# A change to a kernel

A Trainium2 kernel in raw Bass. Each change is traced through the code before it is run; then its result is given, and at the end why.

## The inputs

The reference program's inputs, by name, type and shape:

~~~text
x: float32 [8, 256, 256]
ctx_1024: float32 [8, 256, 256]
mask_BxSxS2_ff1: float32 [8, 256, 256]
mask_BxS2_ff1: float32 [8, 256]
L0_xattn_W_k: float32 [256, 256]
L0_xattn_b_k: float32 [256]
L0_xattn_W_o: float32 [256, 256]
L0_xattn_b_o: float32 [256]
L0_ffn_ln_scale: float32 [256]
L0_ffn_ln_bias: float32 [256]
L0_ffn_gate_w: float32 [8, 256]
L0_ffn_Wg: float32 [8, 256, 512]
L0_ffn_Wu: float32 [8, 256, 512]
L0_ffn_Wd: float32 [8, 512, 256]
L0_ffn_sWg: float32 [256, 512]
L0_ffn_sWu: float32 [256, 512]
L0_ffn_sWd: float32 [512, 256]
~~~

## The kernel

This version passes the check below. Parts that the changes do not touch are left out, as marked.

~~~python
from contextlib import ExitStack
import concourse.bass as bass
from concourse import mybir
from concourse.alu_op_type import AluOpType as ALU
ACT = mybir.ActivationFunctionType
AX = mybir.AxisListType
F32 = mybir.dt.float32
F16 = mybir.dt.float16
BF16 = mybir.dt.bfloat16
I32 = mybir.dt.int32
U32 = mybir.dt.uint32
P = 128
B, S, D = 8, 256, 256
QT = S // P
DC = D // P
T = B * QT
N = B * S
E, TOP_K = 8, 2
I = 512
IC = I // P
CH = D * I // P
ET = N * TOP_K // P + E - 1
ROW = D + 2
LN_EPS = 1e-5
EPS = 1e-5
# ... lines 26 to 33 stand in the diff
        eng.wait_ge(sem, count)
def alone(eng, passed):
    eng.sem_inc(passed, 1)
def xattn_moe_kernel(nc, x, ctx_kd, ctx_dk, cell_mask, seq_mask, wk_t, wo_t, b_o, cols, experts, dispatch, out):
    with ExitStack() as stack:
        def sb(name, shape, dt=F32):
            return stack.enter_context(nc.sbuf_tensor(name, shape, dt))
        def sem(name):
            return stack.enter_context(nc.semaphore(name))
        bank = [stack.enter_context(nc.psum_tensor(f"bank{i}", [P, 512], F32)) for i in range(8)]
# ... lines 44 to 52 left out
        gate_hi = sb("gate_hi", [P, DC, E], F16)
        gate_lo = sb("gate_lo", [P, DC, E], F16)
        ident = sb("ident", [P, P])
        ones_b = sb("ones_b", [P, P], BF16)
        before = sb("before", [P, P], BF16)
        desc = sb("desc", [P, E, T])
        tile_no = sb("tile_no", [1, ET, E], BF16)
        tiny = sb("tiny", [P, 1])
        x1 = sb("x1", [P, T, D])
        rows = sb("rows", [P, T, ROW])
        xt_hi = sb("xt_hi", [P, T, DC, P], F16)
        xt_lo = sb("xt_lo", [P, T, DC, P], F16)
        mv3 = sb("mv3", [P, T, 2])
# ... lines 66 to 73 left out
        xln, x_t, k_t, p, p_t, a_t, xf = [two(slot[i]) for i in range(8, 15)]
# ... lines 75 to 101 left out
        def by_tile(ap):
            return ap.rearrange("p e t -> p t e")
        logit, eq, one1, one2, tmp, expo, cols_incl, offs, zero_first = [et(i) for i in range(9)]
        both = sb("both", [P, E, T], BF16)
        small = sb("small", [P, 12, T])
        ve3, r03, r23, rs3, nm3, m1, mx, m2, z, e2, w1, w2 = [small[:, i, :] for i in range(12)]
        sg_c = sb("sg_c", [P, 2, E])
        n_e = sb("n_e", [P, 4, E])
        n_int = sb("n_int", [P, 2, E], I32)
        posf = sb("posf", [P, T])
        pos = [sb(f"pos{i}", [P, T], U32) for i in range(2)]
        te_cmp = slot[13][0:1, 0:ET * E].rearrange("p (i e) -> p i e", e=E)
        te_f = slot[13][0:1, 320:320 + 2 * ET].rearrange("p (a i) -> p a i", a=2)
        te = sb("te", [1, ET], I32)
# ... lines 116 to 127 left out
        consts_made = sem("consts_made")
# ... lines 129 to 139 left out
        rinv_ready, x1_ready = sem("rinv_ready"), sem("x1_ready")
        stats_ready, mv_ready, ve_ready, ln_ready, r0_ready, nt_ready = (
            sem("stats_ready"), sem("mv_ready"), sem("ve_ready"), sem("ln_ready"), sem("r0_ready"), sem("nt_ready"))
        dve_passed, pool_passed = sem("dve_passed"), sem("pool_passed")
        row_ready, mvx_ready = sem("row_ready"), sem("mvx_ready")
        xf_ready, st3_ready, mv3_ready, txf_done, xhi_ready, xlo_ready, lg_done = (
            sem("xf_ready"), sem("st3_ready"), sem("mv3_ready"), sem("txf_done"), sem("xhi_ready"),
            sem("xlo_ready"), sem("lg_done"))
        whi_ready, wlo_ready = sem("whi_ready"), sem("wlo_ready")
        route = sem("route")
        d_ready, expo_ready, ve3_ready, r03_ready, both_ready, cum_done, pos_ready = (
            sem("d_ready"), sem("expo_ready"), sem("ve3_ready"), sem("r03_ready"), sem("both_ready"),
            sem("cum_done"), sem("pos_ready"))
        w_ready = sem("w_ready")
# ... lines 154 to 168 left out
        def _(sp):
            def load_x(b, q):
                at_least(sp, xln_ready, b - 1)
                at_least(sp, xb_ready, b - 1)
                sp.dma_start(x_in[q], ix(x_v, b)).then_inc(x_loaded[q], 16)
            def load_dk(b, q):
                at_least(sp, k_done, b - 1)
                sp.dma_start(c_dk[q], ix(dk_v, b)).then_inc(dk_loaded[q], 16)
            def load_kd(b, q):
                at_least(sp, a_done, b - 1)
                sp.dma_start(c_kd[q], ix(kd_v, b)).then_inc(kd_loaded[q], 16)
            def load_mask(b, q):
                at_least(sp, logm_ready, b - 1)
                sp.dma_start(cm[q], ix(cm_v, b)).then_inc(cm_loaded[q], 16)
            def load_seq(b):
                at_least(sp, seqm_ready, b)
                sp.dma_start(sm[:, :], seq_mask[bass.ds(b, 1), :].to_broadcast([P, S])).then_inc(sm_loaded, 16)
            def load_chunk(c, q):
                at_least(sp, wlo_ready, c - 1)
                sp.dma_start(stage[q][:, :], experts[bass.ds(c, 1)].rearrange("o p d -> (o p) d")
                             ).then_inc(w_loaded[q], 16)
            load_x(0, 0)
            load_dk(0, 0)
            sp.dma_start(wk[:, :, :], wk_t.rearrange("(c p) q -> p c q", p=P)).then_inc(wk_in, 16)
            load_mask(0, 0)
            load_seq(0)
            sp.dma_start(col[:, :, :], cols).then_inc(cols_in, 16)
            sp.dma_start(bo[:, :], b_o.to_broadcast([P, D])).then_inc(cols_in, 16)
# ... lines 197 to 201 left out
            sp.dma_start(wo[:, :, :], wo_t.rearrange("(c p) o -> p c o", p=P)).then_inc(wo_in, 16)
            load_chunk(1, 1)
            load_kd(1, 1)
            sp.wait_ge(consts_made, 3)
            sp.dma_start(out_v[T], rows[:, T - 1, 0:D]).then_inc(pads_written, 16)
            def pad(b):
                sp.dma_start(disp_v[bass.ds(b * PADS, PADS)].rearrange("i p r -> p i r"),
                             pad_row.rearrange("p (o r) -> p o r", o=1).to_broadcast([P, PADS, ROW])
                             ).then_inc(pads_written, 16)
            def loads(b, q):
                if not isinstance(b, int) or b + 2 < B:
                    load_x(b + 2, q)
# ... lines 214 to 225 stand in the diff
                b = sp.snap(turn * 2 + 2)
                loads(b, 0)
# ... lines 228 to 253 stand in the diff
            load_rows(1, 1)
            for s in (T - 2, T - 1):
                store_shared(s, s % 2)
            load_rows(2, 2)
            load_rows(3, 3)
            with sp.Fori(0, (ET - 3 - 4) // 4) as turn:
                i = sp.snap(turn * 4 + 4)
# ... lines 261 to 265 left out
        def _(pool):
            pool.sem_inc(row_ready, 1)
            pool.memset(tiny[:, :], TINY).then_inc(consts_made, 1)
            pool.memset(pad_row, 0.0).then_inc(tri_zero, 1)
            pool.wait_ge(tri_zero, 1)
            pool.iota(rows[:, T - 1, D + 1:D + 2].bitcast(I32), pattern=[[1, 1]], base=N, channel_multiplier=1
                      ).then_inc(consts_made, 1)
            pool.memset(ident[:, :], 0.0).then_inc(tri_zero, 1)
            pool.wait_ge(tri_zero, 2)
            pool.affine_select(out=ident[:, :], in_=ident[:, :], compare_op=ALU.not_equal, fill=1.0, base=0,
                               pattern=[[-1, P]], channel_multiplier=1).then_inc(consts_made, 1)
# ... lines 277 to 281 left out
            def keep_row(c):
                pool.wait_ge(xf_ready, c + 1)
                pool.tensor_copy(rows[:, bass.ds(c * QT, QT), 0:D], xf).then_inc(row_ready, 1)
            def masks(b, q):
                pool.wait_ge(logm_made, b + 1)
                alone(pool, pool_passed)
                pool.tensor_scalar(cm[q], cm[q], 0.0, MASKED, ALU.is_le, ALU.mult).then_inc(pen_ready, 1)
                pool.wait_ge(seqm_ready, b + 1)
                pool.wait_ge(pen_ready, b + 1)
                pool.tensor_tensor(log_m[:, :, :], log_m[:, :, :], cm[q], ALU.add).then_inc(pen_added, 1)
# ... lines 292 to 297 left out
            pool.memset(ones, 1.0).then_inc(consts_made, 1)
            pool.memset(ones_b[:, :], 1.0).then_inc(consts_made, 1)
            pool.memset(before[:, :], 1.0).then_inc(tri_zero, 1)
            pool.wait_ge(tri_zero, 3)
            pool.affine_select(out=before[:, :], in_=before[:, :], compare_op=ALU.is_gt, fill=0.0, base=0,
                               pattern=[[1, P]], channel_multiplier=-1).then_inc(consts_made, 1)
            residual(1, 1)
            masks(0, 0)
            pool.iota(desc[:, :, :], pattern=[[-1, E], [0, T]], base=E, channel_multiplier=0,
                      allow_small_or_imprecise_dtypes=True).then_inc(consts_made, 1)
            pool.iota(tile_no[:, :, :], pattern=[[1, ET], [0, E]], base=0, channel_multiplier=0,
                      allow_small_or_imprecise_dtypes=True).then_inc(consts_made, 1)
# ... lines 310 to 352 left out
            pool.wait_ge(added, 16 * ET)
        @block.scalar
        def _(act):
            act.preload_act_table_set("natural_log_exp_and_others")
            def split_hi(c, q):
                act.wait_ge(w_loaded[q], 8 * (c - q) + 16)
                act.activation(w_hi[:, bass.ds(c * CH, CH)], stage[q][:, :], ACT.Copy, scale=SW
                               ).then_inc(whi_ready, 1)
            def rough_rstd(n, a, z_):
                act.wait_ge(ve_ready, n)
                act.activation(r0[:, a:z_], ve[:, a:z_], ACT.Ln).then_inc(ln_ready, 1)
                act.wait_ge(ln_ready, n)
                act.activation(r0[:, a:z_], r0[:, a:z_], ACT.Exp, scale=-0.5).then_inc(r0_ready, 1)
# ... lines 366 to 376 left out
            def x_out(b):
                act.wait_ge(tx_done, b + 1)
                act.activation(x_t, two(bank[0][:, :]), ACT.Copy).then_inc(xt_ready, 1)
            def p_out(c):
                act.wait_ge(tp_done, c + 1)
                act.activation(p_t, two(bank[3][:, :]), ACT.Copy).then_inc(pt_ready, 1)
            def a_out(c):
                act.wait_ge(a_done, c + 1)
                act.activation(a_t, two(bank[4][:, :]), ACT.Copy).then_inc(at_ready, 1)
            def xf_hi(c):
                act.wait_ge(txf_done, c + 1)
                act.activation(xt_hi[:, bass.ds(c * QT, QT), :, :],
                               bank[6][:, :].rearrange("p (t c q) -> p t c q", t=QT, c=DC), ACT.Copy, scale=SX
                               ).then_inc(xhi_ready, 1)
            def logs(b, q):
# ... lines 392 to 396 left out
                act.activation(sm_log[:, :], sm[:, :], ACT.Ln, bias=tiny[:, :]).then_inc(logm_made, 1)
            act.wait_ge(consts_made, 3)
            rough_rstd(1, 2, 4)
            act.wait_ge(cols_in, 32)
            def step(b, q):
                reg = not isinstance(b, int)
                if reg or 3 <= b:
                    xf_hi(b - 3)
                if reg or b < B:
                    logs(b, q)
# ... lines 407 to 416 stand in the diff
                    k_out(b)
                if reg or 1 <= b <= B:
# ... lines 419 to 440 stand in the diff
                act.activation(g_act, bank[2 * q][:, :], ACT.Silu, scale=1.0 / (SX * SW)).then_inc(act_ready, 1)
            def h_out(n):
                act.wait_ge(th_done, n + 1)
                at_least(act, d_done, n)
                act.activation(h_hi, bank[4][:, :], ACT.Copy).then_inc(hhi_ready, 1)
            def xe_out(i, q):
                act.wait_ge(tg_done, i + 1)
                act.activation(xe_hi[q], bank[6][:, 0:D].rearrange("p (c t) -> p c t", c=DC), ACT.Copy, scale=SX
                               ).then_inc(ghi_ready, 1)
            def y_out(n, r):
                act.wait_ge(d_done, n + 1)
# ... lines 452 to 474 stand in the diff
                    xe_out(i + 1, (k + 1) % 2)
                silu(i + T, k % 2)
                if y_too:
                    y_out(i + T - 1, (k + 3) % 4)
            expert(0, 0, y_too=False)
# ... lines 480 to 492 left out
        def _(dve):
            def split_lo(c, q):
                dve.wait_ge(whi_ready, c + 1)
                dve.scalar_tensor_tensor(w_lo[:, bass.ds(c * CH, CH)], stage[q][:, :], SW,
                                         w_hi[:, bass.ds(c * CH, CH)], ALU.mult, ALU.subtract
                                         ).then_inc(wlo_ready, 1)
            def seq_penalty(b):
                dve.wait_ge(logm_made, b + 1)
                dve.tensor_scalar(sm[:, :], sm[:, :], 0.0, MASKED, ALU.is_le, ALU.mult).then_inc(smp_ready, 1)
                dve.wait_ge(smp_ready, b + 1)
                dve.tensor_tensor(sm_log[:, :], sm_log[:, :], sm[:, :], ALU.add).then_inc(seqm_ready, 1)
            def add_mask_and_max(c):
# ... lines 505 to 507 left out
                dve.tensor_tensor(p, two(bank[2][:, :]), log_m[:, :, :], ALU.add).then_inc(s_masked, 1)
                dve.wait_ge(s_masked, c + 1)
                dve.tensor_reduce(nmax[:, :], p, AX.X, ALU.max, negate=True).then_inc(max_ready, 1)
            def norms(n, c, q1, b, q, meanwhile=None):
# ... lines 512 to 517 left out
                if c is not None:
                    dve.wait_ge(p_ready, c + 1)
                    dve.reciprocal(rinv[:, :], sums[q1][:, :]).then_inc(rinv_ready, 1)
# ... lines 521 to 528 left out
                    i.then_inc(x1_ready, 1)
# ... lines 530 to 561 left out
            def newton(r, v, t2, res, chain, base):
                dve.tensor_tensor(t2, r, r, ALU.mult).then_inc(chain, 1)
                dve.wait_ge(chain, base + 1)
                dve.scalar_tensor_tensor(t2, t2, -0.5, v, ALU.mult, ALU.mult).then_inc(chain, 1)
                dve.wait_ge(chain, base + 2)
                dve.scalar_tensor_tensor(res, t2, 1.5, r, ALU.add, ALU.mult).then_inc(chain, 1)
                dve.wait_ge(chain, base + 3)
            def xf_stats(c):
                dve.wait_ge(xf_ready, c + 1)
                alone(dve, dve_passed)
                for t in range(QT):
                    i = dve.bn_stats(stats3[:, t, :], xf[:, t, :])
                i.then_inc(st3_ready, 1)
                dve.wait_ge(st3_ready, c + 1)
                alone(dve, dve_passed)
                for t in range(QT):
                    i = dve.bn_aggr(mv_xf[:, t, :], stats3[:, t, :])
                i.then_inc(mvx_ready, 1)
                dve.wait_ge(mvx_ready, c + 1)
                dve.tensor_copy(mv3[:, bass.ds(c * QT, QT), :], mv_xf[:, :, :]).then_inc(mv3_ready, 1)
            def xf_lo(c):
                dve.wait_ge(xhi_ready, c + 1)
                dve.scalar_tensor_tensor(xt_lo[:, bass.ds(c * QT, QT), :, :].rearrange("p t c q -> p (t c q)"),
                                         bank[6][:, :], SX,
                                         xt_hi[:, bass.ds(c * QT, QT), :, :].rearrange("p t c q -> p (t c q)"),
                                         ALU.mult, ALU.subtract).then_inc(xlo_ready, 1)
# ... lines 588 to 594 left out
            dve.tensor_scalar(gate_hi[:, :, :], gate_bias[:, :, 0:E], SG, None, ALU.mult).then_inc(gates_made, 1)
            dve.wait_ge(gates_made, 2)
            dve.scalar_tensor_tensor(gate_lo[:, :, :], gate_bias[:, :, 0:E], SG, gate_hi[:, :, :],
                                     ALU.mult, ALU.subtract).then_inc(gates_made, 1)
            def step(b, q):
                reg = not isinstance(b, int)
                if reg or 1 <= b <= B:
                    add_mask_and_max(b - 1)
                if reg or 3 <= b:
                    xf_lo(b - 3)
                if reg or b < B + 2:
                    def meanwhile():
                        if reg or b < B:
                            seq_penalty(b)
                    norms(b + 2, b - 2 if reg or b >= 2 else None, q, b + 1 if reg or b + 1 < B else None, 1 - q,
                          meanwhile)
# ... lines 611 to 620 stand in the diff
                            ).then_inc(gb_copied, 1)
            step(2, 0)
            with dve.Fori(0, (B - 1 - 3) // 2) as turn:
# ... lines 624 to 703 stand in the diff
                at_least(dve, th_done, n)
                if row is not None:
                    dve.tensor_copy(tok[:, row:row + 1], xg[row][:, D + 1:D + 2].bitcast(U32))
                dve.scalar_tensor_tensor(h, bank[2 * q + 1][:, :], scalar, g_act, ALU.mult, ALU.mult
                                         ).then_inc(h_ready, 1)
            def h_low(n):
                dve.wait_ge(hhi_ready, n + 1)
                dve.tensor_tensor(h_lo, bank[4][:, :], h_hi, ALU.subtract).then_inc(hlo_ready, 1)
            def xe_low(i, q):
                dve.wait_ge(ghi_ready, i + 1)
                dve.scalar_tensor_tensor(xe_lo[q], bank[6][:, 0:D].rearrange("p (c t) -> p c t", c=DC), SX, xe_hi[q],
                                         ALU.mult, ALU.subtract).then_inc(glo_ready, 1)
            def y_shared(s, q):
                dve.wait_ge(d_done, s + 1)
                at_least(dve, shared_stored[q], 8 * (s - q))
# ... lines 719 to 724 stand in the diff
                dve.wait_ge(rows_sent[0], 16 * T)
                dve.tensor_scalar(rows[:, :, D], w2, SH / (SX * SW), None, ALU.mult).then_inc(w_ready, 1)
            def shared(s, q):
# ... lines 728 to 752 stand in the diff
                    xe_low(i + 1, (k + 1) % 2)
                at_least(dve, added, 16 * (i - 3))
                h_mul(i + T, k % 2, xg[k][:, D:D + 1], k)
            expert(0, 0)
            y_shared(T - 1, 1)
# ... lines 758 to 767 left out
        def _(pe):
            pe.wait_ge(consts_made, 3)
            def transposes(dst, src):
                for c in range(2):
                    for t in range(2):
                        i = pe.transpose(dst[:, c, t * P:(t + 1) * P], src[:, t, c * P:(c + 1) * P], ident[:, :])
                return i
            def products(dst, lhs, rhs):
                for m in range(2):
                    for c in range(2):
# ... lines 778 to 807 stand in the diff
                    products(two(bank[1][:, :]), wk, c_dk[q]).then_inc(k_done, 1)
                if s2:
                    pe.wait_ge(p_ready, b)
                    at_least(pe, pt_ready, b - 1)
                    transposes(two(bank[3][:, :]), p).then_inc(tp_done, 1)
                if s1:
                    pe.wait_ge(xln_ready, b + 1)
                    at_least(pe, xt_ready, b)
                    transposes(two(bank[0][:, :]), xln).then_inc(tx_done, 1)
                if s2:
                    pe.wait_ge(pt_ready, b)
                    pe.wait_ge(kd_loaded[1 - q], 8 * (b - 1 - (1 - q)) + 16)
                    at_least(pe, at_ready, b - 1)
                    products(two(bank[4][:, :]), c_kd[1 - q], p_t).then_inc(a_done, 1)
                if s1:
                    pe.wait_ge(xt_ready, b + 1)
                    pe.wait_ge(kt_ready, b + 1)
                    at_least(pe, s_masked, b)
                    products(two(bank[2][:, :]), x_t, k_t).then_inc(s_done, 1)
            pe.wait_ge(wk_in, 16)
            step(0, 0)
            pe.wait_ge(consts_made, 4)
            pe.wait_ge(gates_made, 3)
            for c in range(DC):
                i = pe.matmul(bank[7][:, P:P + 2 * E], ones, gate_bias[:, c, :], start=(c == 0), stop=(c == DC - 1))
            i.then_inc(gb_summed, 1)
            step(1, 1)
            pe.wait_ge(wo_in, 16)
            step(2, 0)
            pe.wait_ge(gb_copied, 1)
            with pe.Fori(0, (B - 1 - 3) // 2) as turn:
# ... lines 839 to 846 stand in the diff
                    for m, (a, part) in enumerate(((a_hi, 0), (a_hi, 1), (a_lo, 0))):
                        i = pe.matmul(dst, a, w[:, part, :], start=(j == 0 and m == 0), stop=(j == n - 1 and m == 2))
                i.then_inc(last, 1)
            def gate_up(n, q, xh, xl, w, between):
                at_least(pe, act_ready, n - 1)
                three(bank[2 * q][:, :], [(xh(c), xl(c), w[:, :, c * I:(c + 1) * I]) for c in range(DC)], g_done)
# ... lines 853 to 856 left out
            def h_trans(n):
                pe.wait_ge(h_ready, n + 1)
                at_least(pe, hlo_ready, n)
                for j in range(IC):
                    i = pe.transpose(bank[4][:, j * P:(j + 1) * P], h[:, j * P:(j + 1) * P], ident[:, :])
                i.then_inc(th_done, 1)
# ... lines 863 to 868 left out
            def down(n, w):
                pe.wait_ge(hlo_ready, n + 1)
                at_least(pe, y_ready, n)
                three(bank[5][:, 0:D],
                      [(h_hi[:, j * P:(j + 1) * P], h_lo[:, j * P:(j + 1) * P],
                        w[:, :, 2 * CH + j * D:2 * CH + (j + 1) * D])
                       for j in range(IC)], d_done)
            w_shared = w_parts[:, :, 0:3 * CH]
            def shared(s, q, between):
                gate_up(s, q,
                        lambda c: xt_hi[:, bass.ds(s, 1), c, :].rearrange("p o q -> p (o q)"),
                        lambda c: xt_lo[:, bass.ds(s, 1), c, :].rearrange("p o q -> p (o q)"), w_shared, between)
            def count_rows():
                pe.wait_ge(both_ready, 1)
                pe.wait_ge(consts_made, 6)
# ... lines 884 to 899 stand in the diff
            shared(T - 1, 1, last_between)
            down(T - 2, w_shared)
            pe.wait_ge(pos_ready, 1)
            pe.wait_ge(wlo_ready, 3 * (E + 1))
            def weights(i):
                off = pe.value_load(te[0:1, bass.ds(i, 1)], min_val=3 * CH, max_val=3 * E * CH)
# ... lines 906 to 929 left out
def kernel(**inputs):
# ... lines 931 to 939 left out
    gate, up, down = (_np.concatenate([f[pre + "s" + n][None], f[pre + n]]) for n in ("Wg", "Wu", "Wd"))
# ... lines 941 to 964 left out
~~~

## The check

Each version is built for the chip and then run in the instruction-level simulator with its race detector on. The run must end, and the outputs must be finite and agree with the reference within bounds. A version can fail by a data race, a semaphore race, a deadlock, NaN or inf, wrong values, a read of memory that it has not written, or a refusal by the build. The simulator fills memory that was never written with NaN and refuses most reads of bytes that still belong to an earlier tile.

## Change 1, to the kernel above

~~~diff
--- before.py
+++ after.py
@@ -26,8 +26,9 @@
 TINY = 2.0 ** -64
 MASKED = -1e30
 SX, SW, SG, SH = 2.0 ** 8, 2.0 ** 6, 2.0 ** 8, 4.0
-CHUNKS_A = 9
-FIRST_CHUNKS = 2
+CHUNKS_A = 8
+FIRST_CHUNKS = 3
+ROUTED = 7
 PADS = -(-ET // B)
 def at_least(eng, sem, count):
     if not (isinstance(count, int) and count <= 0):
@@ -214,12 +215,13 @@
                 if not isinstance(b, int) or 1 <= b < B - 1:
                     load_dk(b + 1, 1 - q)
                     load_mask(b + 1, 1 - q)
-                load_chunk(b + FIRST_CHUNKS, q)
+                load_chunk(b + FIRST_CHUNKS, 1 - q)
                 if not isinstance(b, int) or b + 1 < B:
                     load_seq(b + 1)
                 if not isinstance(b, int) or 1 <= b < B - 1:
                     load_kd(b + 1, 1 - q)
                 pad(b)
+            load_chunk(2, 0)
             loads(0, 0)
             loads(1, 1)
             with sp.Fori(0, (B - 2 - 2) // 2) as turn:
@@ -228,26 +230,26 @@
                 loads(b + 1, 1)
             loads(B - 2, 0)
             loads(B - 1, 1)
-            load_chunk(B + FIRST_CHUNKS, B % 2)
             def store_shared(s, q):
                 sp.wait_ge(y_ready, s + 1)
                 sp.dma_start(ix(out_v, s), y[q]).then_inc(shared_stored[q], 16)
             c0 = FIRST_CHUNKS + CHUNKS_A
             load_chunk(c0, c0 % 2)
             load_chunk(c0 + 1, (c0 + 1) % 2)
-            load_chunk(c0 + 2, c0 % 2)
-            store_shared(0, 0)
-            with sp.Fori(0, (T - 3 - 1) // 2) as turn:
-                s = sp.snap(turn * 2 + 1)
-                load_chunk(s + c0 + 2, (c0 + 1) % 2)
-                store_shared(s, 1)
-                load_chunk(s + c0 + 3, c0 % 2)
-                store_shared(s + 1, 0)
-            load_chunk(T - 3 + c0 + 2, (c0 + 1) % 2)
+            for s in range(ROUTED - 1):
+                store_shared(s, s % 2)
+            def store_and_load(s, q, c):
+                store_shared(s - 1, 1 - q)
+                load_chunk(c, c0 % 2)
+                load_chunk(c + 1, (c0 + 1) % 2)
+            with sp.Fori(0, (T - 3 - ROUTED) // 2) as turn:
+                for k in range(2):
+                    store_and_load(sp.snap(turn * 2 + ROUTED + k), (ROUTED + k) % 2, sp.snap(turn * 4 + 2 * k + c0 + 2))
+            store_and_load(T - 3, (T - 3) % 2, 3 * (E + 1) - 2)
+            store_shared(T - 3, (T - 3) % 2)
             def load_rows(i, q):
                 at_least(sp, h_ready, i + T - 3)
                 sp.dma_start(xg[q], ix(disp_v, i)).then_inc(xg_loaded[q], 16)
-            store_shared(T - 3, (T - 3) % 2)
             for i in range(2):
                 sp.wait_ge(rows_sent[i], 16 * T)
             load_rows(0, 0)
@@ -407,10 +409,12 @@
                 if reg or 1 <= b <= B:
                     exps(b - 1, 1 - q)
                 if reg or 1 <= b <= CHUNKS_A:
-                    split_hi(b + FIRST_CHUNKS - 1, 1 - q)
+                    split_hi(b + FIRST_CHUNKS - 1, q)
+                if not reg and b == B:
+                    p_out(b - 1)
                 if reg or b < B + 2:
                     rough_rstd(b + 2, 0 if reg or b >= 2 else 2, 4 if reg or b + 1 < B else 2)
-                if reg or 1 <= b <= B:
+                if reg or 1 <= b < B:
                     p_out(b - 1)
                 if reg or b < B:
                     x_out(b)
@@ -419,22 +423,15 @@
                     a_out(b - 1)
             step(0, 0)
             for c in range(FIRST_CHUNKS):
-                split_hi(c, c)
+                split_hi(c, c % 2)
             step(1, 1)
             step(2, 0)
             with act.Fori(0, (B - 1 - 3) // 2) as turn:
                 b = act.snap(turn * 2 + 3)
                 step(b, 1)
                 step(b + 1, 0)
-            for b in range(B - 1, B + 3):
-                step(b, b % 2)
-            act.wait_ge(ve3_ready, 1)
-            act.activation(r03, ve3, ACT.Ln).then_inc(ln_ready, 1)
-            act.wait_ge(ln_ready, B + 4)
-            act.activation(r03, r03, ACT.Exp, scale=-0.5).then_inc(r03_ready, 1)
-            act.wait_ge(d_ready, 1)
-            act.activation(expo, tmp, ACT.Exp).then_inc(expo_ready, 1)
-            act.preload_act_table(ACT.Silu)
+            step(B - 1, (B - 1) % 2)
+            step(B, B % 2)
             def silu(n, q):
                 act.wait_ge(g_done, n + 1)
                 at_least(act, h_ready, n)
@@ -452,23 +449,39 @@
                 at_least(act, added, 16 * (n - T - 3))
                 act.activation(y[r], bank[5][:, 0:D], ACT.Copy, scale=1.0 / (SH * SW)
                                ).then_inc(y_ready, 1)
+            act.preload_act_table(ACT.Silu)
+            silu(0, 0)
+            xf_hi(B - 2)
+            h_out(0)
+            silu(1, 1)
+            act.preload_act_table_set("natural_log_exp_and_others")
+            rough_rstd(B + 3, 0, 2)
+            xf_hi(B - 1)
+            act.wait_ge(ve3_ready, 1)
+            act.activation(r03, ve3, ACT.Ln).then_inc(ln_ready, 1)
+            act.wait_ge(ln_ready, B + 4)
+            act.activation(r03, r03, ACT.Exp, scale=-0.5).then_inc(r03_ready, 1)
+            act.preload_act_table(ACT.Silu)
+            for s in range(2, ROUTED):
+                h_out(s - 1)
+                silu(s, s % 2)
+                if s == ROUTED - 3:
+                    act.preload_act_table_set("natural_log_exp_and_others")
+                    act.wait_ge(d_ready, 1)
+                    act.activation(expo, tmp, ACT.Exp).then_inc(expo_ready, 1)
+                    act.preload_act_table(ACT.Silu)
             c0 = FIRST_CHUNKS + CHUNKS_A
-            silu(0, 0)
-            split_hi(c0, c0 % 2)
-            def shared(s, q):
-                h_out(s - 1)
-                silu(s, q)
-                split_hi(s + c0, (c0 + q) % 2)
-            shared(1, 1)
-            shared(2, 0)
-            with act.Fori(0, (T - 1 - 3) // 2) as turn:
-                s = act.snap(turn * 2 + 3)
-                shared(s, 1)
-                shared(s + 1, 0)
+            with act.Fori(0, (T - 1 - ROUTED) // 2) as turn:
+                for k in range(2):
+                    s = act.snap(turn * 2 + ROUTED + k)
+                    c = act.snap(turn * 4 + 2 * k + c0)
+                    h_out(s - 1)
+                    silu(s, (ROUTED + k) % 2)
+                    split_hi(c, c0 % 2)
+                    split_hi(c + 1, (c0 + 1) % 2)
             h_out(T - 2)
             xe_out(0, 0)
             silu(T - 1, 1)
-            split_hi(T - 1 + c0, (c0 + T - 1) % 2)
             def expert(i, k, more=True, y_too=True):
                 h_out(i + T - 1)
                 if more:
@@ -611,10 +624,10 @@
                 if reg or 2 <= b < B + 2:
                     xf_stats(b - 2)
                 if reg or 1 <= b <= CHUNKS_A:
-                    split_lo(b + FIRST_CHUNKS - 1, 1 - q)
+                    split_lo(b + FIRST_CHUNKS - 1, q)
             step(0, 0)
             for c in range(FIRST_CHUNKS):
-                split_lo(c, c)
+                split_lo(c, c % 2)
             step(1, 1)
             dve.wait_ge(gb_summed, 1)
             dve.tensor_copy(sg_c[:, :, :], bank[7][:, P:P + 2 * E].rearrange("p (a e) -> p a e", a=2)
@@ -624,80 +637,8 @@
                 b = dve.snap(turn * 2 + 3)
                 step(b, 1)
                 step(b + 1, 0)
-            for b in range(B - 1, B + 3):
-                step(b, b % 2)
-            count = [0]
-            def then(i):
-                i.then_inc(route, 1)
-                count[0] += 1
-                dve.wait_ge(route, count[0])
-            def over_experts(ap):
-                return ap.rearrange("p (o t) -> p o t", o=1).to_broadcast([P, E, T])
-            def over_tiles(ap):
-                return ap.rearrange("p (e o) -> p e o", o=1).to_broadcast([P, E, T])
-            dve.wait_ge(mv3_ready, B)
-            dve.tensor_scalar(ve3, mv3[:, :, 1], LN_EPS, None, ALU.add).then_inc(ve3_ready, 1)
-            dve.wait_ge(ve3_ready, 1)
-            dve.wait_ge(r03_ready, 1)
-            newton(r03, ve3, r23, rs3, route, count[0])
-            count[0] += 3
-            dve.scalar_tensor_tensor(nm3, mv3[:, :, 0], -1.0, rs3, ALU.mult, ALU.mult)
-            then(dve.tensor_scalar(r23, rs3, 1.0 / (SX * SG), None, ALU.mult))
-            dve.wait_ge(lg_done, B)
-            dve.tensor_tensor(logit, bank[7][:, 0:P].rearrange("p (t e) -> p e t", e=E), over_experts(r23), ALU.mult)
-            then(dve.tensor_tensor(tmp, over_tiles(sg_c[:, 0, :]), over_experts(nm3), ALU.mult))
-            then(dve.tensor_tensor(logit, logit, tmp, ALU.add))
-            then(dve.tensor_tensor(logit, logit, over_tiles(sg_c[:, 1, :]), ALU.add))
-            then(dve.tensor_reduce(m1, by_tile(logit), AX.X, ALU.max))
-            dve.tensor_tensor(tmp, logit, over_experts(m1), ALU.subtract).then_inc(d_ready, 1)
-            then(dve.tensor_tensor(eq, logit, over_experts(m1), ALU.is_equal))
-            dve.wait_ge(consts_made, 8)
-            then(dve.tensor_tensor(eq, eq, desc[:, :, :], ALU.mult))
-            then(dve.tensor_reduce(mx, by_tile(eq), AX.X, ALU.max))
-            then(dve.tensor_tensor(one1, desc[:, :, :], over_experts(mx), ALU.is_equal))
-            then(dve.scalar_tensor_tensor(logit, one1, -1e30, logit, ALU.mult, ALU.add))
-            then(dve.tensor_reduce(m2, by_tile(logit), AX.X, ALU.max))
-            then(dve.tensor_tensor(eq, logit, over_experts(m2), ALU.is_equal))
-            then(dve.tensor_tensor(eq, eq, desc[:, :, :], ALU.mult))
-            then(dve.tensor_reduce(mx, by_tile(eq), AX.X, ALU.max))
-            then(dve.tensor_tensor(one2, desc[:, :, :], over_experts(mx), ALU.is_equal))
-            dve.tensor_tensor(both[:, :, :], one1, one2, ALU.add).then_inc(both_ready, 1)
-            dve.wait_ge(expo_ready, 1)
-            then(dve.tensor_reduce(z, by_tile(expo), AX.X, ALU.add))
-            then(dve.tensor_tensor(tmp, expo, one2, ALU.mult))
-            then(dve.tensor_reduce(e2, by_tile(tmp), AX.X, ALU.add))
-            then(dve.scalar_tensor_tensor(z, z, EPS, e2, ALU.mult, ALU.add))
-            then(dve.tensor_scalar(z, z, 1.0, None, ALU.add))
-            then(dve.reciprocal(w1, z))
-            then(dve.tensor_tensor(w2, w1, e2, ALU.mult))
-            dve.wait_ge(row_ready, B + 1)
-            dve.tensor_scalar(rows[:, :, D], w1, SH / (SX * SW), None, ALU.mult).then_inc(w_ready, 1)
-            then(dve.memset(zero_first, 1.0))
-            dve.wait_ge(cum_done, 1)
-            then(dve.tensor_copy(tmp, bank[7][:, 2 * P:3 * P].rearrange("p (e t) -> p e t", e=E)))
-            then(dve.memset(zero_first[:, :, 0:1], 0.0))
-            flat = lambda ap: ap.rearrange("p e t -> p (e t)")
-            then(dve.tensor_tensor_scan(flat(cols_incl), flat(zero_first), flat(tmp), 0.0, ALU.mult, ALU.add))
-            then(dve.tensor_tensor(offs, cols_incl, tmp, ALU.subtract))
-            then(dve.tensor_scalar(n_int[:, 0, :], cols_incl[:, :, T - 1], float(P - 1), None, ALU.add))
-            then(dve.tensor_scalar(n_int[:, 1, :], n_int[:, 0, :], 7, None, ALU.logical_shift_right))
-            dve.memset(n_e[:, 2, :], 1.0)
-            then(dve.tensor_copy(n_e[:, 0, :], n_int[:, 1, :]))
-            then(dve.tensor_tensor_scan(n_e[:, 1, :], n_e[:, 2, :], n_e[:, 0, :], 0.0, ALU.mult, ALU.add))
-            then(dve.tensor_tensor(n_e[:, 3, :], n_e[:, 1, :], n_e[:, 0, :], ALU.subtract))
-            then(dve.tensor_scalar(n_e[:, 3, :], n_e[:, 3, :], float(P), None, ALU.mult))
-            then(dve.tensor_tensor(offs, offs, over_tiles(n_e[:, 3, :]), ALU.add))
-            then(dve.tensor_tensor(offs, offs, bank[7][:, 3 * P:4 * P].rearrange("p (e t) -> p e t", e=E), ALU.add))
-            for k, one in enumerate((one1, one2)):
-                then(dve.tensor_tensor(tmp, offs, one, ALU.mult))
-                then(dve.tensor_reduce(posf[:, :], by_tile(tmp), AX.X, ALU.add))
-                i = dve.tensor_copy(pos[k][:, :], posf[:, :])
-                then(i)
-            then(dve.tensor_tensor(te_cmp[:, :, :], tile_no[:, :, :],
-                                   n_e[0:1, 1, :].rearrange("p (o e) -> p o e", o=1).to_broadcast([1, ET, E]), ALU.is_ge))
-            then(dve.tensor_reduce(te_f[:, 0, :], te_cmp[:, :, :], AX.X, ALU.add))
-            then(dve.tensor_scalar(te_f[:, 1, :], te_f[:, 0, :], float(E - 1), 3.0 * CH, ALU.min, ALU.mult))
-            dve.tensor_scalar(te[:, :], te_f[:, 1, :], 3.0 * CH, None, ALU.add).then_inc(pos_ready, 1)
+            step(B - 1, (B - 1) % 2)
+            step(B, B % 2)
             def h_mul(n, q, scalar, row=None):
                 dve.wait_ge(u_done, n + 1)
                 dve.wait_ge(act_ready, n + 1)
@@ -719,6 +660,86 @@
                 dve.scalar_tensor_tensor(y[q], bank[5][:, 0:D], 1.0 / (SH * SW),
                                          x1[:, bass.ds(s, 1), :].rearrange("p o d -> p (o d)"), ALU.mult, ALU.add
                                          ).then_inc(y_ready, 1)
+            count = [0]
+            def then(i):
+                i.then_inc(route, 1)
+                count[0] += 1
+                dve.wait_ge(route, count[0])
+            def over_experts(ap):
+                return ap.rearrange("p (o t) -> p o t", o=1).to_broadcast([P, E, T])
+            def over_tiles(ap):
+                return ap.rearrange("p (e o) -> p e o", o=1).to_broadcast([P, E, T])
+            def flat(ap):
+                return ap.rearrange("p e t -> p (e t)")
+            def third_norm():
+                dve.wait_ge(mv3_ready, B)
+                dve.tensor_scalar(ve3, mv3[:, :, 1], LN_EPS, None, ALU.add).then_inc(ve3_ready, 1)
+            def logits():
+                dve.wait_ge(ve3_ready, 1)
+                dve.wait_ge(r03_ready, 1)
+                newton(r03, ve3, r23, rs3, route, count[0])
+                count[0] += 3
+                dve.scalar_tensor_tensor(nm3, mv3[:, :, 0], -1.0, rs3, ALU.mult, ALU.mult)
+                then(dve.tensor_scalar(r23, rs3, 1.0 / (SX * SG), None, ALU.mult))
+                dve.wait_ge(lg_done, B)
+                dve.tensor_tensor(logit, bank[7][:, 0:P].rearrange("p (t e) -> p e t", e=E), over_experts(r23), ALU.mult)
+                then(dve.tensor_tensor(tmp, over_tiles(sg_c[:, 0, :]), over_experts(nm3), ALU.mult))
+                then(dve.tensor_tensor(logit, logit, tmp, ALU.add))
+                then(dve.tensor_tensor(logit, logit, over_tiles(sg_c[:, 1, :]), ALU.add))
+                then(dve.tensor_reduce(m1, by_tile(logit), AX.X, ALU.max))
+            def choices():
+                dve.tensor_tensor(tmp, logit, over_experts(m1), ALU.subtract).then_inc(d_ready, 1)
+                then(dve.tensor_tensor(eq, logit, over_experts(m1), ALU.is_equal))
+                dve.wait_ge(consts_made, 8)
+                then(dve.tensor_tensor(eq, eq, desc[:, :, :], ALU.mult))
+                then(dve.tensor_reduce(mx, by_tile(eq), AX.X, ALU.max))
+                then(dve.tensor_tensor(one1, desc[:, :, :], over_experts(mx), ALU.is_equal))
+                then(dve.scalar_tensor_tensor(logit, one1, -1e30, logit, ALU.mult, ALU.add))
+                then(dve.tensor_reduce(m2, by_tile(logit), AX.X, ALU.max))
+                then(dve.tensor_tensor(eq, logit, over_experts(m2), ALU.is_equal))
+                then(dve.tensor_tensor(eq, eq, desc[:, :, :], ALU.mult))
+                then(dve.tensor_reduce(mx, by_tile(eq), AX.X, ALU.max))
+                then(dve.tensor_tensor(one2, desc[:, :, :], over_experts(mx), ALU.is_equal))
+                dve.tensor_tensor(both[:, :, :], one1, one2, ALU.add).then_inc(both_ready, 1)
+            def places():
+                dve.wait_ge(expo_ready, 1)
+                then(dve.memset(zero_first, 1.0))
+                dve.wait_ge(cum_done, 1)
+                then(dve.tensor_copy(tmp, bank[7][:, 2 * P:3 * P].rearrange("p (e t) -> p e t", e=E)))
+                then(dve.memset(zero_first[:, :, 0:1], 0.0))
+                then(dve.tensor_tensor_scan(flat(cols_incl), flat(zero_first), flat(tmp), 0.0, ALU.mult, ALU.add))
+                then(dve.tensor_tensor(offs, cols_incl, tmp, ALU.subtract))
+                then(dve.tensor_scalar(n_int[:, 0, :], cols_incl[:, :, T - 1], float(P - 1), None, ALU.add))
+                then(dve.tensor_scalar(n_int[:, 1, :], n_int[:, 0, :], 7, None, ALU.logical_shift_right))
+                dve.memset(n_e[:, 2, :], 1.0)
+                then(dve.tensor_copy(n_e[:, 0, :], n_int[:, 1, :]))
+                then(dve.tensor_tensor_scan(n_e[:, 1, :], n_e[:, 2, :], n_e[:, 0, :], 0.0, ALU.mult, ALU.add))
+                then(dve.tensor_tensor(n_e[:, 3, :], n_e[:, 1, :], n_e[:, 0, :], ALU.subtract))
+                then(dve.tensor_scalar(n_e[:, 3, :], n_e[:, 3, :], float(P), None, ALU.mult))
+            def positions():
+                then(dve.tensor_tensor(offs, offs, over_tiles(n_e[:, 3, :]), ALU.add))
+                then(dve.tensor_tensor(offs, offs, bank[7][:, 3 * P:4 * P].rearrange("p (e t) -> p e t", e=E), ALU.add))
+                for k, one in enumerate((one1, one2)):
+                    then(dve.tensor_tensor(tmp, offs, one, ALU.mult))
+                    then(dve.tensor_reduce(posf[:, :], by_tile(tmp), AX.X, ALU.add))
+                    i = dve.tensor_copy(pos[k][:, :], posf[:, :])
+                    then(i)
+            def weights_and_tiles():
+                then(dve.tensor_tensor(te_cmp[:, :, :], tile_no[:, :, :],
+                                       n_e[0:1, 1, :].rearrange("p (o e) -> p o e", o=1).to_broadcast([1, ET, E]), ALU.is_ge))
+                then(dve.tensor_reduce(te_f[:, 0, :], te_cmp[:, :, :], AX.X, ALU.add))
+                then(dve.tensor_scalar(te_f[:, 1, :], te_f[:, 0, :], float(E - 1), 3.0 * CH, ALU.min, ALU.mult))
+                dve.tensor_scalar(te[:, :], te_f[:, 1, :], 3.0 * CH, None, ALU.add).then_inc(pos_ready, 1)
+                dve.wait_ge(expo_ready, 1)
+                then(dve.tensor_reduce(z, by_tile(expo), AX.X, ALU.add))
+                then(dve.tensor_tensor(tmp, expo, one2, ALU.mult))
+                then(dve.tensor_reduce(e2, by_tile(tmp), AX.X, ALU.add))
+                then(dve.scalar_tensor_tensor(z, z, EPS, e2, ALU.mult, ALU.add))
+                then(dve.tensor_scalar(z, z, 1.0, None, ALU.add))
+                then(dve.reciprocal(w1, z))
+                then(dve.tensor_tensor(w2, w1, e2, ALU.mult))
+                dve.wait_ge(row_ready, B + 1)
+                dve.tensor_scalar(rows[:, :, D], w1, SH / (SX * SW), None, ALU.mult).then_inc(w_ready, 1)
             shared_scale = SH / (SX * SW)
             c0 = FIRST_CHUNKS + CHUNKS_A
             def second_weights():
@@ -728,25 +749,39 @@
                 h_low(s - 1)
                 h_mul(s, q, shared_scale)
                 y_shared(s - 1, 1 - q)
-                split_lo(s + c0, (c0 + q) % 2)
+            def shared_and_split(first, count):
+                with dve.Fori(0, count // 2) as turn:
+                    for k in range(2):
+                        s = dve.snap(turn * 2 + first + k)
+                        c = dve.snap(turn * 4 + 2 * (k + first - ROUTED) + c0)
+                        shared(s, (first + k) % 2)
+                        split_lo(c, c0 % 2)
+                        split_lo(c + 1, (c0 + 1) % 2)
             h_mul(0, 0, shared_scale)
-            split_lo(c0, c0 % 2)
-            shared(1, 1)
+            xf_lo(B - 2)
+            norms(B + 3, B - 1, (B - 1) % 2, None, None, lambda: h_low(0))
+            xf_stats(B - 1)
+            third_norm()
+            h_mul(1, 1, shared_scale)
+            y_shared(0, 0)
+            xf_lo(B - 1)
             shared(2, 0)
-            with dve.Fori(0, (9 - 3) // 2) as turn:
-                s = dve.snap(turn * 2 + 3)
-                shared(s, 1)
-                shared(s + 1, 0)
+            logits()
+            shared(3, 1)
+            choices()
+            shared(4, 0)
+            places()
+            shared(5, 1)
+            positions()
+            shared(6, 0)
+            weights_and_tiles()
+            shared_and_split(ROUTED, 4)
             second_weights()
-            with dve.Fori(0, (T - 1 - 9) // 2) as turn:
-                s = dve.snap(turn * 2 + 9)
-                shared(s, 1)
-                shared(s + 1, 0)
+            shared_and_split(ROUTED + 4, 4)
             h_low(T - 2)
             xe_low(0, 0)
             h_mul(T - 1, 1, shared_scale)
             y_shared(T - 2, 0)
-            split_lo(T - 1 + c0, (c0 + T - 1) % 2)
             def expert(i, k, more=True):
                 h_low(i + T - 1)
                 if more:
@@ -778,30 +813,34 @@
                         i = pe.matmul(dst[:, m, :], lhs[:, c, m * P:(m + 1) * P], rhs[:, c, :],
                                       start=(c == 0), stop=(c == 1))
                 return i
+            def xf_trans(c):
+                pe.wait_ge(xf_ready, c + 1)
+                for t in range(QT):
+                    for m in range(DC):
+                        i = pe.transpose(bank[6][:, (t * DC + m) * P:(t * DC + m + 1) * P],
+                                         xf[:, t, m * P:(m + 1) * P], ident[:, :])
+                i.then_inc(txf_done, 1)
+            def gate_products(c):
+                pe.wait_ge(xlo_ready, c + 1)
+                for t in range(QT):
+                    pair = [(xt_hi, gate_hi), (xt_hi, gate_lo), (xt_lo, gate_hi)]
+                    for m in range(DC):
+                        for j, (a, g) in enumerate(pair):
+                            i = pe.matmul(bank[7][:, bass.ds((c * QT + t) * E, E)],
+                                          a[:, bass.ds(c * QT + t, 1), m, :].rearrange("p o q -> p (o q)"),
+                                          g[:, m, :], start=(m == 0 and j == 0), stop=(m == DC - 1 and j == 2))
+                i.then_inc(lg_done, 1)
             def step(b, q):
                 reg = not isinstance(b, int)
                 s1, s2, s3, s4 = reg or b < B, reg or 1 <= b <= B, reg or 2 <= b <= B + 1, reg or 3 <= b
                 if s4:
-                    pe.wait_ge(xf_ready, b - 2)
-                    for t in range(QT):
-                        for c in range(DC):
-                            i = pe.transpose(bank[6][:, (t * DC + c) * P:(t * DC + c + 1) * P],
-                                             xf[:, t, c * P:(c + 1) * P], ident[:, :])
-                    i.then_inc(txf_done, 1)
+                    xf_trans(b - 3)
                 if s3:
                     pe.wait_ge(at_ready, b - 1)
                     at_least(pe, x1_ready, b - 2)
                     products(two(bank[5][:, :]), a_t, wo).then_inc(o_done, 1)
                 if s4:
-                    pe.wait_ge(xlo_ready, b - 2)
-                    for t in range(QT):
-                        pair = [(xt_hi, gate_hi), (xt_hi, gate_lo), (xt_lo, gate_hi)]
-                        for c in range(DC):
-                            for j, (a, g) in enumerate(pair):
-                                i = pe.matmul(bank[7][:, bass.ds((b * QT - 3 * QT + t) * E, E)],
-                                              a[:, bass.ds(b * QT - 3 * QT + t, 1), c, :].rearrange("p o q -> p (o q)"),
-                                              g[:, c, :], start=(c == 0 and j == 0), stop=(c == DC - 1 and j == 2))
-                    i.then_inc(lg_done, 1)
+                    gate_products(b - 3)
                 if s1:
                     pe.wait_ge(dk_loaded[q], 8 * (b - q) + 16)
                     at_least(pe, kt_ready, b)
@@ -839,8 +878,8 @@
                 b = pe.snap(turn * 2 + 3)
                 step(b, 1)
                 step(b + 1, 0)
-            for b in range(B - 1, B + 3):
-                step(b, b % 2)
+            step(B - 1, (B - 1) % 2)
+            step(B, B % 2)
             def three(dst, pairs, last):
                 n = len(pairs)
                 for j, (a_hi, a_lo, w) in enumerate(pairs):
@@ -884,16 +923,27 @@
                 flat = both[:, :, :].rearrange("p e t -> p (e t)")
                 pe.matmul(bank[7][:, 2 * P:3 * P], ones_b[:, :], flat, start=True, stop=True)
                 pe.matmul(bank[7][:, 3 * P:4 * P], before[:, :], flat, start=True, stop=True).then_inc(cum_done, 1)
+            def shared_and_down(s, q):
+                shared(s, q, lambda: h_trans(s - 1))
+                down(s - 1, w_shared)
             pe.wait_ge(wlo_ready, 3)
-            shared(0, 0, count_rows)
-            for s in range(1, 3):
-                shared(s, s % 2, lambda: h_trans(s - 1))
-                down(s - 1, w_shared)
-            with pe.Fori(0, (T - 1 - 3) // 2) as turn:
-                s = pe.snap(turn * 2 + 3)
+            shared(0, 0, lambda: None)
+            step(B + 1, (B + 1) % 2)
+            pe.wait_ge(x1_ready, B)
+            shared_and_down(1, 1)
+            xf_trans(B - 1)
+            shared(2, 0, lambda: h_trans(1))
+            gate_products(B - 1)
+            down(1, w_shared)
+            shared_and_down(3, 1)
+            shared_and_down(4, 0)
+            count_rows()
+            for s in range(5, ROUTED):
+                shared_and_down(s, s % 2)
+            with pe.Fori(0, (T - 1 - ROUTED) // 2) as turn:
+                s = pe.snap(turn * 2 + ROUTED)
                 for k in range(2):
-                    shared(s + k, (1 + k) % 2, lambda: h_trans(s + k - 1))
-                    down(s + k - 1, w_shared)
+                    shared_and_down(s + k, (ROUTED + k) % 2)
             def last_between():
                 h_trans(T - 2)
                 rows_trans(0, 0)
~~~

### Trace

1. The diff, in order.
 - Constants: `CHUNKS_A` 8, `FIRST_CHUNKS` 3, `ROUTED` 7, so `c0` = 11.
 - SP: chunk 2 is loaded before `loads(0, 0)`, `loads` uses stage `1 - q`, and chunks 11 and up go two per shared tile (`w_loaded`, `shared_stored`).
 - ACT: chunk parity changes and `p_out(7)` moves. Steps 9 and 10 are unrolled among `silu` and `h_out`, with table reloads.
 - DVE: the same chunk parity. Routing is cut into functions between `shared` calls (`route`, `d_ready`, `expo_ready`, `pos_ready`, `w_ready`, slot 13, `et` views).
 - PE: steps 9 and 10 are unrolled between shared tiles, and `count_rows` follows tile 4 (banks 0 to 7).

2. Do chunk numbers and stage halves agree in the steps? `load_chunk(b + FIRST_CHUNKS, 1 - q)` gives 3→1 at b=0, 4→0 at b=1, 10→0 at b=7. ACT and DVE use `b + FIRST_CHUNKS - 1, q`: 3→1 at b=1, 6→0 at b=4, 10→0 at b=8. The initial loop takes 0, 1, 2 with `c % 2`. `split_hi(2, 0)` waits for 32 on `w_loaded[0]`, the second load of that half. Numbers agree.

3. Can `load_chunk(2, 0)` stall SP early? It waits for `wlo_ready` >= 1, which is `split_lo(0)` after DVE `step(0, 0)`. That step touches batches 0 and 1, whereas `loads(0, 0)` brings x(2), chunk 3 and seq(1). The initial loads partly lie in left-out lines. Nothing printed in step 0 needs `loads(0, 0)`. In general chunk b+3 waits for `wlo_ready` >= b+2, split in step b-1, and is consumed in step b+1. No cycle.

4. Later chunks. SP loads 11 on half 1 and 12 on half 0, then stores tiles 0 to 5. Its loop has three turns: (s=7, c=13,14), (8, 15,16), up to (12, 23,24). The tail is s=13 with 25,26. Stored tiles are 6 to 11, then 12, then 13. ACT has four turns: s=7 splits 11,12 and s=14 splits 25,26. DVE with first=7 gives 11, 13, 15, 17; with first=11, `turn * 4 + 2 * (k + 4) + 11` gives 19, 21, 23, 25. In all 27 chunks are split, matching `3 * (E + 1)`.

5. Could SP and DVE lock there? Loads 13 and 14 follow `store_shared(6, 0)`, which needs `y_ready` 7. `y_shared(6, 0)` runs in DVE `shared(7, 1)`, before the splits of 11 and 12, and those are already loaded. Loads 25 and 26 need y 12 (in `shared(13)`) and `wlo_ready` 24 and 25 (s=13). `y_shared(14, 0)` waits for 112 on `shared_stored[0]`, seven stores, tiles 0 to 12; they come. Closed.

6. PE banks at the seam. `shared(0, 0)` writes banks 0 and 1. Step 7 had waited for `xt_ready` 8 and `kt_ready` 8, so their readers finished. Step 9 writes bank 6 after step 8 waited for `xlo_ready` 6, and bank 5 after `x1_ready` 7. `pe.wait_ge(x1_ready, B)` precedes `down(0)` on bank 5. Tile 1 writes banks 2 and 3, whose readers closed by `p_ready` 8 and `pt_ready` 8 in step 8. `h_trans(0)` writes bank 4 after `at_ready` 8, waited in step 9. `xf_trans(7)` reuses bank 6 after `xlo_ready` 7. No bank has two users at once; the PSUM page of the Trainium skill says two engines on one bank and quadrant collide, so these waits matter.

7. Does moving `p_out(7)` before `rough_rstd(10, ...)` hang? It needs `tp_done` 8. PE step 8 first needs `xf_ready` 6 (norms of step 7), `xlo_ready` 6 and `p_ready` 8, the last from `exps(7)` earlier on ACT. None needs `r0_ready` 10. It runs once, since the later branch is now `1 <= b < B`.

8. The interleave with `norms(11, 7, 1, None, None, lambda: h_low(0))`. ACT order: `silu(0)`, `xf_hi(6)`, `h_out(0)`, `silu(1)`, `rough_rstd(11)`. `h_low(0)` needs `hhi_ready` 1, so `th_done` 1, which PE issues only after `x1_ready` 8. That increment is inside the same `norms`. Is `meanwhile` called after it? The call is in left-out lines. The printed part puts reciprocal and `x1_ready` near the start (520 and 529), with 530 to 561 behind. Nothing printed shows the call earlier. Given that order, PE does `h_trans(0)`, ACT does `h_out(0)`, DVE passes `h_low(0)`, ACT gets `g_done` 2 and `ve_ready` 11, and DVE then gets `r0_ready` 11. The unused q becoming None also rests there.

9. Continue. `xf_trans(7)` needs `xf_ready` 8. PE before it needs only `hlo_ready` 1. ACT `xf_hi(7)` then gives `xhi_ready` 8. DVE has `third_norm`, `h_mul(1)`, `y_shared(0)` (`d_done` 1), `xf_lo(7)`. ACT's wait for `ve3_ready` is met. `ln_ready`: calls 1 to 11 give 11, the extra Ln gives 12 = `B + 4`. PE `shared(2)` takes `h_ready` 2, and `gate_products(7)` takes `xlo_ready` 8. `logits` follows DVE `shared(2)` and needs `lg_done` 8, issued before `down(1)`. `y_shared(1)` needs `down(1)`, which needs `hlo_ready` 2 and `y_ready` 1. All are met.

10. Exp and count. `choices` raises `d_ready` and `both_ready` after DVE tile 3. ACT computes `expo` after `silu(4)`, and DVE `shared(4)` needs only `silu(4)`. `tmp` is next written in `places`, after `expo_ready` 1. PE `count_rows` comes after `down(3)`, which needs `hlo_ready` 4 and `y_ready` 3, both given before `places` waits for `cum_done`. Logits in bank 7 were read before `both_ready`. `positions` later reads columns 384 to 511, which no one overwrites.

11. The order of `pos_ready` and `w_ready` is reversed. `pos` and `te` are complete at `pos_ready`; `rows[:, :, D]` carries its own `w_ready`. Pool's dispatch waits are left out, but a separate semaphore covers each product. `second_weights` sits between DVE tiles 10 and 11 and needs `rows_sent[0]` 256; nothing printed makes that depend on tile 11. `w2` is closed by `then`.

12. Lifetimes. Routing views and slot 13 now live together with `h`, `g_act`, `y`. Slot 13 is `a_t`; its last reader, the step 9 product, is ordered before `te_cmp` through `x1_ready` 8. Where `et` and `h` lie is left out, so overlap can neither be shown nor excluded.

13. Weighing: no fault follows from the printed lines. The riskiest new access is `down(0)` on bank 5 just after the last attention product, closed by `pe.wait_ge(x1_ready, B)`. The remaining doubts are slot aliasing, then the place of `meanwhile`. The forecast is a pass.

Verdict before the run: it passes the check (chance of passing: 74 in 100).

### Result

The version passed the check.

## Why change 1 passed

A near version deadlocked:

~~~text
DeadlockException: Deadlock detected!
simulate(): machine quiescent with 5 timeline(s) still parked — deadlock:
  Core 0: SP waits for DVE, DVE waits for ACT, ACT waits for SP.
  The program has branches, so an instruction said to be still to come may never run.
  Core 0: SP is stuck at I-4868 (FusedRegOps, just before kernel.py:189): wlo_ready (Sem170) is 11 and must be >= 12. DVE I-1977 (TensorScalarPtr, kernel.py:508) would add 1, but comes 2 instructions after I-4930, where DVE is stuck; 7 more instructions would add to it.
[cut]
~~~

From that version to this one:

~~~diff
--- before.py
+++ after.py
@@ -235,4 +235,5 @@
                 sp.dma_start(ix(out_v, s), y[q]).then_inc(shared_stored[q], 16)
             c0 = FIRST_CHUNKS + CHUNKS_A
+            load_chunk(c0, c0 % 2)
             load_chunk(c0 + 1, (c0 + 1) % 2)
             for s in range(ROUTED - 1):
~~~

The easiest place to break is the supply of weight chunks after the attention steps, because two chunks are now split per shared tile and `c0` is 11. SP must issue every chunk from 11 to 26 exactly once and in order. Chunks 0 to 10 give `wlo_ready` 11. `load_chunk(c0, c0 % 2)` then waits for 10 and brings chunk 11 into half 1, `load_chunk(c0 + 1, (c0 + 1) % 2)` waits for 11 and brings chunk 12 into half 0, and `store_and_load` brings 13 to 26.

The near version lacks the first of these loads. Half 1 then has received chunks 1, 3, 5, 7 and 9, so `w_loaded[1]` stands at 80. `split_hi(11, 1)` waits for 8 * (11 - 1) + 16 = 96, so ACT waits for SP. `split_lo(11, 1)` needs `whi_ready` 12, so DVE waits for ACT. SP passes the load of chunk 12 and stops at chunk 13, which needs `wlo_ready` 12. The message gives exactly this: `wlo_ready` is 11 and must be >= 12, with the ring SP, DVE, ACT. The part of it shown here does not name ACT's semaphore; the 80 against 96 is computed from the code.

The deciding rule comes from the code: each chunk's wait counts its own load and all earlier loads of its half.

On a chip. No chip run of this version is shown, and a pass in the simulator leaves that open.

The trace in hindsight. The forecast was right. Steps 4 and 5 decided it: 11 and 12 loaded ahead, 13 to 26 in the loop and tail, 27 chunks in all.

Step 9, "needs only `hlo_ready` 1", is false: `h_trans(0)` also waits for `h_ready` 1, and `pe.wait_ge(x1_ready, B)` stands before it. Step 10, "`shared(4)` needs only `silu(4)`", is false: `h_low(3)` needs `hhi_ready` 4 and `y_shared(3)` needs `d_done` 4. Both waits are met.

Step 8 (where `meanwhile` is called), step 11 (Pool's waits) and step 12 (where `et` and `h` lie) rested on left-out lines. The pass settles all three for the simulator.

To carry over. When a change regroups a double-buffered stream of loads into a prologue and a loop, list every index the consumers take and find its one load, then compare each half's semaphore total with the first wait after the seam.
